# Symmetrised normalised adjacency applied to x, second adjacency product, residual, layer normalisation

A Trainium2 kernel in raw Bass, and a series of changes to it. Each change is traced through the code, then its result is given.

The kernel walks the 16 row blocks of `adj`: the tensor engine transposes the matching column tiles into PSUM, Vector adds them to the rows with `add_chunk`, and Pool accumulates column sums from which, with the row sums that `add_chunk` leaves in `part_sum`, `degrees` and `invert_root` make `dinv`. Scalar and Vector split each operand into a high and a low part, and `passes` multiplies them in three matmuls; panel 0 and the last four panels accumulate during the walk, and the other eleven are multiplied from `store`, which `mirror` and `store_mirrors` complete with the transposed tiles. The scaled results go into `z`, rearranged into 32-row strips. A second loop turns strips of `adj`, multiplies them by `z`, adds `x` and normalises each row block. Each engine has its own queue, and explicit semaphores order every exchange between queues.

## The reference

~~~python
import numpy as np
import jax
import jax.numpy as jnp
def _softmax(x, axis=-1):
    return jax.nn.softmax(x, axis=axis)
def _gelu(x):
    return jax.nn.gelu(x, approximate=True)
def _silu(x):
    return jax.nn.silu(x)
def _sigmoid(x):
    return jax.nn.sigmoid(x)
def _layernorm(x, axis=-1, eps=1e-05):
    m = jnp.mean(x, axis=axis, keepdims=True)
    v = jnp.var(x, axis=axis, keepdims=True)
    return (x - m) / jnp.sqrt(v + eps)
def _scatter_add(tgt, idx, src, axis=0):
    return tgt.at[idx].add(src)
def _segment_sum(src, seg, n):
    return jax.ops.segment_sum(src, seg, n)
kernel_name = 'mk_adj_resnorm_d1_adj_r2_fb550d'
def setup_inputs(seed: int=0):
    np.random.seed(seed)
    _w = jnp.asarray
    def _rec_inputs():
        import jax
        import jax.numpy as jnp
        _gk = jax.random.key(seed)
        x = 7.22e-05 + 1 * jax.random.normal(jax.random.fold_in(_gk, 1), (2048, 512), jnp.float32)
        _w = (1.0 + jnp.arange(2048, dtype=jnp.float32)) ** (-0.5)
        _w = _w / _w.mean()
        _pij = jnp.clip(0.000976562 * _w[:, None] * _w[None, :], 0.0, 1.0)
        _a = jax.random.uniform(jax.random.fold_in(_gk, 2), (2048, 2048)) < _pij
        _a = jnp.logical_or(_a, jnp.swapaxes(_a, -1, -2))
        _a = jnp.logical_or(_a, jnp.eye(2048, dtype=bool))
        _af = _a.astype(jnp.float32)
        _d = jnp.maximum(_af.sum(-1), 1.0) ** (-0.5)
        _af = _af * _d[..., :, None] * _d[..., None, :]
        adj = _af
        return (x, adj)
    x, adj = _rec_inputs()
    def _L0_gnn_setup():
        import jax, jax.numpy as jnp
        import numpy as np
        N = 4096
        D = 512
        def adjacent_mat(adj):
            adj = adj + jnp.eye(adj.shape[0], dtype=adj.dtype)
            deg = jnp.sum(adj, axis=1)
            dinv = jnp.where(deg > 0, deg ** (-0.5), 0.0).astype(adj.dtype)
            return dinv[:, None] * adj * dinv[None, :]
        key = jax.random.key(seed)
        k1, k2 = jax.random.split(key)
        x = jax.random.normal(k1, (N, D), dtype=jnp.float32)
        Coefficient2 = 1e-08 * jnp.ones((N, N), dtype=jnp.float32)
        A = jax.random.uniform(k2, (N, N), dtype=jnp.float32)
        return {'x': x, 'Coefficient2': Coefficient2, 'A': A}
    _L0_gnn_all = _L0_gnn_setup()
    _L0_gnn_in = {k: v for k, v in _L0_gnn_all.items() if k in ()}
    del _L0_gnn_all
    return {'x': x, 'adj': adj}
def reference(x, adj):
    import jax
    import jax.numpy as jnp
    def _L0_gnn_ref(x, Coefficient2, A):
        import jax, jax.numpy as jnp
        import numpy as np
        N = 4096
        D = 512
        def adjacent_mat(adj):
            adj = adj + jnp.eye(adj.shape[0], dtype=adj.dtype)
            deg = jnp.sum(adj, axis=1)
            dinv = jnp.where(deg > 0, deg ** (-0.5), 0.0).astype(adj.dtype)
            return dinv[:, None] * adj * dinv[None, :]
        A_c = jax.lax.stop_gradient(A)
        adj = adjacent_mat((A_c + A_c.T) * 0.5)
        y = Coefficient2 @ adj
        y = y @ x
        return y
    x = _layernorm(x + _L0_gnn_ref(x, adj, adj), axis=-1)
    return x
_drawn_inputs = setup_inputs
def setup_inputs(seed=0):
    import zlib
    import numpy as np
    out = dict(_drawn_inputs(seed))
    spreads = {}
    factors = {}
    for name, (base, spread) in spreads.items():
        noise = np.random.default_rng([zlib.crc32(name.encode()), seed]).standard_normal(out[name].shape)
        drawn = base * np.exp(spread * noise) if base else spread * noise
        out[name] = jnp.asarray(drawn.astype(out[name].dtype))
    for name, factor in factors.items():
        out[name] = (out[name] * factor).astype(out[name].dtype)
    return out
~~~

## The kernel

This version passes the check below.

~~~python
def build(nc, x, adj, out):
    from contextlib import ExitStack
    import concourse.bass as bass
    from concourse import mybir
    F32, F32R = mybir.dt.float32, mybir.dt.float32r
    ALU = mybir.AluOpType
    ACT = mybir.ActivationFunctionType
    AXIS = mybir.AxisListType
    P = 128
    N, D = x.shape
    NB = N // P
    G = 4
    NR = NB - G
    CB = 4
    NC = NB // CB
    S = 32
    NS = P // S
    SLOTS = 6
    KEPT = 4
    F = 4
    PANEL = NB * P * F
    LOT = G * P * F
    EPS = 1e-5
    TINY = 1e-30
    REST = [3, 2, 1] + list(range(NR - 1, G - 1, -1))
    MADE = list(range(NR, NB)) + [0] + REST
    GROUPS = [3, 0, 2, 1]
    a_rows = adj.rearrange("(b p) (n c) -> b p n c", p=P, c=P)
    a_cols = adj.rearrange("(k p) (m c) -> m p k c", p=P, c=P)
    a_strips = adj.rearrange("(m q u) (g s c) -> m s q u g c", u=NS, q=S, s=NS, c=P)
    x_rows = x.rearrange("(b p) d -> b p d", p=P)
    out_rows = out.rearrange("(b p) d -> b p d", p=P)
    ctx = ExitStack()
    with ctx:
        place = [1152]
        def at(name, shape, dt, offset):
            return nc.alloc_sbuf_tensor_at(name, shape, dt, offset=offset)
        def room(size):
            offset = place[0]
            place[0] += -(-size // 32) * 32
            return offset
        def sb(name, shape, dt):
            size = F
            for n in shape[1:]:
                size *= n
            return at(name, shape, dt, room(size))
        def sem(name):
            return ctx.enter_context(nc.semaphore(name))
        u_hi = sb("u_hi", [P, NB, D], F32R)
        u_lo_at = room(NB * D * F)
        u_lo = at("u_lo", [P, NB, D], F32R, u_lo_at)
        u_x = at("u_x", [P, NB, D], F32, u_lo_at)
        store_at = room((NR - 1) * PANEL)
        store = at("store", [P, NR - 1, NB, P], F32, store_at)
        store_lo = at("store_lo", [P, NR - 1, NB, P], F32R, store_at)
        w_hi_at = room(2 * PANEL)
        w_hi = at("w_hi", [P, 2, NB, P], F32R, w_hi_at)
        early_at = place[0]
        col_slots = [sb(f"col_slot{j}", [P, NB - 2 - j, P], F32) for j in range(3)]
        c0_at = room(PANEL)
        c0 = at("c0", [P, NB, P], F32, c0_at)
        c0_lo = at("c0_lo", [P, NB, P], F32R, c0_at)
        col_acc = sb("col_acc", [P, NB - 1, P], F32)
        lots_at = room(KEPT * 2 * LOT)
        lots_s, lots_r = [[at(f"lots_{name}{j}", [P, n, 2, G, P], dt, where) for j, (n, where) in
                           enumerate(((KEPT, lots_at), (SLOTS - KEPT, w_hi_at + PANEL)))]
                          for name, dt in (("s", F32), ("r", F32R))]
        w_next = at("w_next", [P, NB, P], F32R, early_at)
        x_res = at("x_res", [P, 2, D], F32, early_at)
        y_out = at("y_out", [P, 2, D], F32, early_at + 2 * D * F)
        z3_at = early_at + PANEL
        z0_at = z3_at + 2 * CB * D * F
        z_raw_at = z0_at + 2 * CB * D * F
        z_raw = at("z_raw", [P, 2, 2, D], F32R, z_raw_at)
        assert z_raw_at + 2 * 2 * D * F <= place[0]
        def panel_at(p):
            return store_at + (p - 1) * PANEL
        z = {g: at(f"z{g}", [P, 2, CB, D], F32R, where) for g, where in
             ((3, z3_at), (0, z0_at), (2, panel_at(2)), (1, panel_at(10)))}
        strips = [at(f"strips{j}", [P, NS, NC, P], F32, panel_at(p)) for j, p in enumerate((1, 9))]
        turned = [at(f"turned{j}", [P, NB, P], F32, panel_at(p)) for j, p in enumerate((8, 7))]
        w2_lo = [at(f"w2_lo{j}", [P, NB, P], F32R, panel_at(p)) for j, p in enumerate((6, 5))]
        ident = sb("ident", [P, P], F32)
        ident2 = sb("ident2", [P, P], F32)
        ones = sb("ones", [P, 1], F32)
        mhalf = sb("mhalf", [P, 1], F32)
        part_sum = sb("part_sum", [P, NB, 5], F32)
        row_sum = sb("row_sum", [P, NB], F32)
        deg = sb("deg", [P, NB], F32)
        deg_pos = sb("deg_pos", [P, NB], F32)
        deg_safe = sb("deg_safe", [P, NB], F32)
        deg_pow = sb("deg_pow", [P, NB], F32)
        dinv = sb("dinv", [P, NB], F32)
        dinv_half = sb("dinv_half", [P, NB], F32)
        stats = sb("stats", [P, 2, 6], F32)
        mean_var = sb("mean_var", [P, 2, 2], F32)
        var_eps = sb("var_eps", [P, 2], F32)
        rstd = sb("rstd", [P, 2], F32)
        ps = ctx.enter_context(nc.psum_tensor("ps", [P, 8, CB * P], F32))
        acc_last = [ps[:, m] for m in range(G)]
        acc_first = ps[:, G]
        csum = ps[:, G + 1]
        tp = [ps[:, n].rearrange("p (b c) -> p b c", c=P) for n in (G + 2, G + 3)]
        parked = [ps[:, m].rearrange("p (b c) -> p b c", c=P) for m in range(G)]
        acc_rest = [ps[:, G + 3], csum, ps[:, G + 2], ps[:, 0]]
        acc2 = [ps[:, 1], ps[:, 2]]
        s_const = sem("constants_made")
        s_ident = sem("ident_made")
        s_in = [sem(f"step_loaded{k}") for k in range(NB)]
        s_in0 = [sem(f"step0_half_loaded{h}") for h in range(2)]
        s_x = [sem(f"x_loaded{k}") for k in range(NB)]
        s_tc = sem("cols_transposed")
        s_add = sem("row_chunk_added")
        s_c0 = sem("col0_chunk_added")
        s_d0 = sem("col0_diag_added")
        s_diag = sem("store_diag_added")
        s_diagl = sem("lot_diag_added")
        s_tm = sem("row_mirrored_in_psum")
        s_mir = sem("mirror_stored")
        s_mhi = sem("corner_hi_ready")
        s_mlo = sem("corner_lo_ready")
        s_near = sem("next_col_acc_made")
        s_ca = sem("last_col_acc_made")
        s_cb = sem("col_acc_made")
        s_ones = sem("col_sum_in_psum")
        s_rsum = sem("row_summed")
        s_deg = sem("deg_made")
        s_safe = sem("deg_safe_made")
        s_pos = sem("deg_pos_made")
        s_pow = sem("deg_pow_made")
        s_dinv = sem("dinv_made")
        s_dhalf = sem("dinv_half_made")
        s_uh = sem("u_hi_ready")
        s_ul = sem("u_lo_ready")
        s_whi = sem("lot_hi_ready")
        s_wlo = sem("lot_lo_ready")
        s_p0hi = sem("panel0_hi_ready")
        s_p0lo = sem("panel0_lo_ready")
        s_prod = sem("step_multiplied")
        s_hi = sem("rest_hi_ready")
        s_lo = sem("rest_lo_ready")
        s_mm = sem("rest_panel_done")
        s_zh = sem("z_hi_ready")
        s_zl = sem("z_lo_ready")
        s_zstrip = [sem(f"z_in_strips{j}") for j in range(2)]
        s_row2 = [sem(f"strips_loaded{j}") for j in range(2)]
        s_at = sem("strips_turned")
        s_hi2 = sem("hi2_ready")
        s_lo2 = sem("lo2_ready")
        s_mm2 = sem("panel2_done")
        s_xres = [sem(f"xres_loaded{j}") for j in range(2)]
        s_res = sem("residual_added")
        s_stat = sem("stats_made")
        s_var = sem("var_made")
        s_veps = sem("var_eps_made")
        s_rstd = sem("rstd_made")
        s_y = sem("y_normalised")
        s_out = [sem(f"out_stored{j}") for j in range(2)]
        block = ctx.enter_context(nc.Block())
        def slot_of(k):
            return KEPT + k if k < SLOTS - KEPT else k % KEPT
        def lot(k, lots, part):
            j = slot_of(k)
            return lots[0][:, j, part] if j < KEPT else lots[1][:, j - KEPT, part]
        def lot_sum(k):
            return lot(k, lots_s, 0)
        def lot_lo(k):
            return lot(k, lots_r, 0)
        def lot_hi(k):
            return lot(k, lots_r, 1)
        def row(k, b0, b1):
            if b1 == 1:
                return c0[:, 0:1]
            if b0 >= NR:
                return lot_sum(k)[:, b0 - NR:b1 - NR]
            return store[:, b0 - 1:b1 - 1, k]
        def col(k, b0, b1):
            return c0[:, b0:b1] if k == 0 else col_slots[(k - 1) % 3][:, b0 - k - 1:b1 - k - 1]
        def chunks_of(k):
            if k == 0:
                return [(0, 1), (1, 5), (5, 9), (9, NR), (NR, NB)]
            return [(b, min(b + CB, NR)) for b in range(k, NR, CB)] + [(max(k, NR), NB)]
        def chunk_at(k):
            return sum(len(chunks_of(j)) for j in range(k))
        def mirrors_of(k):
            return [(i, max(b0, k + 1), b1) for i, (b0, b1) in enumerate(chunks_of(k)) if b1 > k + 1]
        def mirror_at(k):
            return sum(len(mirrors_of(j)) for j in range(1, min(k, NR)))
        MIRRORS = mirror_at(NR)
        FIRST = chunks_of(0)[1:]
        FIRST = [(0, FIRST[0][1])] + FIRST[1:]
        def first_group(k):
            return next(n for n, (b0, b1) in enumerate(FIRST) if b0 <= k < b1)
        def near_chunk(k):
            return chunk_at(k) + next(i for i, (b0, b1) in enumerate(chunks_of(k)) if b0 <= k + 1 < b1) + 1
        def last_part(k):
            return (max(k + 2, NR), NB) if k + 2 < NB else None
        def main_part(k):
            return (k + 2, NR) if k + 2 < NR else None
        def last_parts(k):
            return sum(last_part(j) is not None for j in range(k))
        def main_parts(k):
            return sum(main_part(j) is not None for j in range(k))
        def hi_of(n):
            return w_next if n == 1 else w_hi[:, (n + 1) % 2 if n == 0 else n % 2]
        def w_hi2(j):
            return w_hi[:, 1 - j]
        def place_of(m):
            return S * (m % CB), m // CB
        def z_before(n):
            return 64 * (n // 2)
        @block.sync
        def _(sp):
            def load_first():
                h = 9
                sp.dma_start(c0[:, 1:h], a_cols[0, :, 1:h]).then_inc(s_in0[0], 16)
                sp.dma_start(c0[:, 0:1], a_rows[0, :, 0:1]).then_inc(s_in0[0], 16)
                sp.dma_start(store[:, 0:h - 1, 0], a_rows[0, :, 1:h]).then_inc(s_in0[0], 16)
                sp.dma_start(c0[:, h:NB], a_cols[0, :, h:NB]).then_inc(s_in0[1], 16)
                sp.dma_start(store[:, h - 1:NR - 1, 0], a_rows[0, :, h:NR]).then_inc(s_in0[1], 16)
                sp.dma_start(lot_sum(0), a_rows[0, :, NR:NB]).then_inc(s_in0[1], 16)
                sp.dma_start(u_x[:, 0], x_rows[0]).then_inc(s_x[0], 16)
            def load_step(k):
                if k < NR:
                    sp.dma_start(store[:, k - 1:NR - 1, k], a_rows[k, :, k:NR]).then_inc(s_in[k], 16)
                if k < NB - 1:
                    if k > 3:
                        sp.wait_ge(s_tc, chunk_at(k - 2))
                    sp.dma_start(col(k, k + 1, NB), a_cols[k, :, k + 1:NB]).then_inc(s_in[k], 16)
                if k >= SLOTS:
                    sp.wait_ge(s_prod, k - KEPT + 1)
                b = max(k, NR)
                sp.dma_start(lot_sum(k)[:, b - NR:G], a_rows[k, :, b:NB]).then_inc(s_in[k], 16)
                sp.dma_start(u_x[:, k], x_rows[k]).then_inc(s_x[k], 16)
            def z_to_strips(n):
                part, g = place_of(MADE[n])
                sp.wait_ge(s_zl, n + 1)
                for t in (0, 2, 1, 3):
                    sp.dma_start(z[g][part:part + S, :, t].bitcast(F32),
                                 z_raw[S * t:S * t + S, n % 2].bitcast(F32)).then_inc(s_zstrip[n % 2], 16)
            def load_strips(q, j):
                for s in (0, 2, 1, 3):
                    sp.dma_start(strips[j][S * s:S * s + S], a_strips[q, s]).then_inc(s_row2[j], 16)
            load_first()
            for k in range(1, NB):
                load_step(k)
            for n in range(NB):
                z_to_strips(n)
                if n == 7:
                    sp.wait_ge(s_mm, 3)
                    load_strips(0, 0)
                if n == 10:
                    sp.wait_ge(s_mm, 6)
                    load_strips(1, 1)
                if n == 12:
                    for j in range(2):
                        sp.dma_start(x_res[:, j], x_rows[j]).then_inc(s_xres[j], 16)
            def next_panel(q, j):
                sp.wait_ge(s_at, NC * (q + 1))
                load_strips(q + 2, j)
                sp.wait_ge(s_res, q + 1)
                sp.dma_start(x_res[:, j], x_rows[q + 2]).then_inc(s_xres[j], 16)
                store_out(q, j)
            def store_out(q, j):
                sp.wait_ge(s_y, q + 1)
                sp.dma_start(out_rows[q], y_out[:, j]).then_inc(s_out[j], 16)
            with sp.Fori(0, NB // 2 - 1) as i:
                for j in range(2):
                    next_panel(2 * i + j, j)
            for j in range(2):
                store_out(NB - 2 + j, j)
            for j in range(2):
                sp.wait_ge(s_out[j], 16 * (NB // 2))
        @block.gpsimd
        def _(pool):
            nc.gpsimd.memset(ones[:], 1.0).then_inc(s_const, 1)
            nc.gpsimd.memset(ident[:], 0.0).then_inc(s_const, 1)
            nc.gpsimd.memset(ident2[:], 0.0).then_inc(s_const, 1)
            nc.gpsimd.memset(mhalf[:], -0.5).then_inc(s_const, 1)
            nc.gpsimd.memset(col_acc[:], 0.0).then_inc(s_const, 1)
            pool.wait_ge(s_const, 5)
            for t, v in ((ident, 1.0), (ident2, 2.0)):
                nc.gpsimd.affine_select(out=t[:], in_=t[:], compare_op=ALU.not_equal, fill=v, base=0,
                                        pattern=[[-1, P]], channel_multiplier=1).then_inc(s_ident, 1)
            pool.wait_ge(s_ident, 2)
            def accumulate(k, b0, b1, signal):
                nc.gpsimd.tensor_tensor(col_acc[:, b0 - 1:b1 - 1], col_acc[:, b0 - 1:b1 - 1], row(k, b0, b1),
                                        ALU.add).then_inc(signal, 1)
            def invert_root(k):
                pool.wait_ge(s_safe, k + 1)
                nc.gpsimd.tensor_tensor(deg_pow[:, k:k + 1], deg_safe[:, k:k + 1], mhalf[:],
                                        ALU.pow).then_inc(s_pow, 1)
                pool.wait_ge(s_pow, k + 1)
                pool.wait_ge(s_pos, k + 1)
                nc.gpsimd.tensor_tensor(dinv[:, k:k + 1], deg_pow[:, k:k + 1], deg_pos[:, k:k + 1],
                                        ALU.mult).then_inc(s_dinv, 1)
            for k in range(NB):
                if k < NB - 1:
                    if k >= 1:
                        pool.wait_ge(s_ca, last_parts(k))
                        pool.wait_ge(s_cb, main_parts(k))
                    pool.wait_ge(s_add, near_chunk(k))
                    accumulate(k, k + 1, k + 2, s_near)
                if last_part(k):
                    pool.wait_ge(s_add, chunk_at(k + 1))
                    accumulate(k, *last_part(k), s_ca)
                invert_root(k)
                if main_part(k):
                    accumulate(k, *main_part(k), s_cb)
                if 1 <= k < NR:
                    diag = store[:, k - 1, k]
                    nc.gpsimd.tensor_tensor(diag, diag, ident2[:], ALU.add).then_inc(s_diag, 1)
            def rstd_of(q, j):
                pool.wait_ge(s_veps, q + 1)
                nc.gpsimd.tensor_tensor(rstd[:, j:j + 1], var_eps[:, j:j + 1], mhalf[:], ALU.pow).then_inc(s_rstd, 1)
            with pool.Fori(0, NB // 2) as i:
                for j in range(2):
                    rstd_of(2 * i + j, j)
        @block.tensor
        def _(pe):
            def passes(out_, hi, lo, mov_hi, mov_lo, first, last):
                nc.tensor.matmul(out_, hi, mov_hi, start=first, stop=False)
                nc.tensor.matmul(out_, hi, mov_lo, start=False, stop=False)
                return nc.tensor.matmul(out_, lo, mov_hi, start=False, stop=last)
            def first_step():
                for i, (b0, b1) in enumerate(chunks_of(0)):
                    if i in (0, 3):
                        pe.wait_ge(s_in0[i // 3], 48)
                    if i >= 2:
                        pe.wait_ge(s_add, i - 1)
                    for b in range(b0, b1):
                        if i:
                            nc.tensor.transpose(parked[i - 1][:, b - b0], row(0, b, b + 1)[:, 0], ident[:])
                    for b in range(b0, b1):
                        last = nc.tensor.transpose(tp[i % 2][:, b - b0], c0[:, b], ident[:])
                    last.then_inc(s_tc, 1)
            def transpose_cols(k, i, b0, b1):
                pe.wait_ge(s_add, chunk_at(k) + i)
                if k > NR + 1:
                    pe.wait_ge(s_mlo, k - 1 - NR)
                for b in range(b0, b1):
                    src = row(k, b, b + 1) if b == k else col(k, b, b + 1)
                    last = nc.tensor.transpose(tp[0][:, b - b0], src[:, 0], ident[:])
                last.then_inc(s_tc, 1)
            def mirror(k, n, i, b0, b1):
                pe.wait_ge(s_add, chunk_at(k) + i + 1)
                if n:
                    pe.wait_ge(s_mir, n)
                for b in range(b0, b1):
                    last = nc.tensor.transpose(tp[1][:, b - b0], row(k, b, b + 1)[:, 0], ident[:])
                last.then_inc(s_tm, 1)
            def mirror_corner(k):
                pe.wait_ge(s_diagl, k - NR + 1)
                pe.wait_ge(s_add, chunk_at(k + 2))
                for b in range(k + 1, NB):
                    last = nc.tensor.transpose(tp[0][:, b - k - 1], row(k, b, b + 1)[:, 0], ident[:])
                last.then_inc(s_tm, 1)
            def col_sums(k):
                pe.wait_ge(s_near, k)
                pe.wait_ge(s_deg, k)
                nc.tensor.matmul(csum[:, k:k + 1], col_acc[:, k - 1], ones[:], start=True, stop=True).then_inc(s_ones, 1)
            def multiply_unit(k, m):
                if m == 0:
                    pe.wait_ge(s_ul, k + 1)
                    pe.wait_ge(s_wlo, k + 1)
                    if k == 0:
                        pe.wait_ge(s_c0, len(FIRST))
                    if k > NR:
                        pe.wait_ge(s_mlo, k - NR)
                if m < G:
                    last = passes(acc_last[m], lot_hi(k)[:, m], lot_lo(k)[:, m], u_hi[:, k], u_lo[:, k],
                                  k == 0, k == NB - 1)
                else:
                    pe.wait_ge(s_p0lo, first_group(k) + 1)
                    last = passes(acc_first, w_hi[:, 0, k], c0_lo[:, k], u_hi[:, k], u_lo[:, k],
                                  k == 0, k == NB - 1)
                    last.then_inc(s_prod, 1)
            def multiply_rest(n, tiles):
                p = REST[n]
                for t in tiles:
                    if n == 0 and t == 0:
                        pe.wait_ge(s_mir, MIRRORS)
                    if t % CB == 0:
                        pe.wait_ge(s_lo, NC * n + t // CB + 1)
                    last = passes(acc_rest[n % 4], hi_of(n)[:, t], store_lo[:, p - 1, t], u_hi[:, t], u_lo[:, t],
                                  t == 0, t == NB - 1)
                if t == NB - 1:
                    last.then_inc(s_mm, 1)
            pe.wait_ge(s_ident, 2)
            first_step()
            for k in range(1, NB):
                cols_left = list(enumerate(chunks_of(k)))
                mirrors_left = [(mirror_at(k - 1) + n, m) for n, m in enumerate(mirrors_of(k - 1))] if 2 <= k <= NR else []
                units_left = list(range(G + 1)) if k >= 2 else []
                pe.wait_ge(s_in[k], 16 * ((k < NR) + (k < NB - 1) + 1))
                summed = False
                while cols_left or mirrors_left or units_left:
                    if cols_left:
                        i, (b0, b1) = cols_left.pop(0)
                        transpose_cols(k, i, b0, b1)
                    if mirrors_left:
                        n, (i, b0, b1) = mirrors_left.pop(0)
                        mirror(k - 1, n, i, b0, b1)
                    if units_left:
                        multiply_unit(k - 2, units_left.pop(0))
                    if not summed:
                        col_sums(k)
                        summed = True
                if k > NR:
                    multiply_rest(0, range(CB * (k - NR - 1), CB * (k - NR)))
                    mirror_corner(k - 1)
            for m in range(G + 1):
                multiply_unit(NB - 2, m)
            multiply_rest(0, range(CB * (NB - NR - 1), NB - 2))
            for m in range(G + 1):
                multiply_unit(NB - 1, m)
            multiply_rest(0, range(NB - 2, NB))
            for n in range(1, len(REST)):
                if n == 2:
                    pe.wait_ge(s_mlo, G - 1)
                elif n > 2:
                    pe.wait_ge(s_zl, n + 2 if n > 3 else 1)
                multiply_rest(n, range(NB))
            def multiply2(q, j, ready=lambda i: None):
                for i, g in enumerate(GROUPS):
                    ready(i)
                    pe.wait_ge(s_lo2, NC * q + i + 1)
                    for t in range(CB):
                        last = passes(acc2[j], w_hi2(j)[:, CB * g + t], w2_lo[j][:, CB * g + t],
                                      z[g][:, 0, t], z[g][:, 1, t],
                                      i == 0 and t == 0, i == NC - 1 and t == CB - 1)
                last.then_inc(s_mm2, 1)
            def z_ready(i):
                for j in range(2):
                    pe.wait_ge(s_zstrip[j], 128 * (i + 1))
            multiply2(0, 0, z_ready)
            multiply2(1, 1)
            with pe.Fori(1, NB // 2) as i:
                for j in range(2):
                    q = 2 * i + j
                    pe.wait_ge(s_res, q - 1)
                    multiply2(q, j)
        @block.scalar
        def _(act):
            def lot_high(k):
                if k < NR:
                    act.wait_ge(s_add, chunk_at(k + 1))
                else:
                    act.wait_ge(s_diagl, k - NR + 1)
                b = max(k, NR) - NR
                nc.scalar.activation(lot_hi(k)[:, b:G], lot_sum(k)[:, b:G], ACT.Copy).then_inc(s_whi, 1)
            def store_mirrors(k):
                for n, (i, b0, b1) in enumerate(mirrors_of(k)):
                    act.wait_ge(s_tm, mirror_at(k) + n + 1)
                    nc.scalar.activation(store[:, k - 1, b0:b1], tp[1][:, 0:b1 - b0], ACT.Copy).then_inc(s_mir, 1)
            def corner_high(k):
                act.wait_ge(s_tm, MIRRORS + k - NR + 1)
                act.wait_ge(s_prod, NB - KEPT)
                j = slot_of(k + 1)
                nc.scalar.activation(lots_r[0][:, j:j + NB - 1 - k, 1, k - NR], tp[0][:, 0:NB - 1 - k],
                                     ACT.Copy).then_inc(s_mhi, 1)
            def first_high(n):
                act.wait_ge(s_c0, n + 1)
                if n == 0:
                    act.wait_ge(s_d0, 1)
                b0, b1 = FIRST[n]
                nc.scalar.activation(w_hi[:, 0, b0:b1], c0[:, b0:b1], ACT.Copy).then_inc(s_p0hi, 1)
            def u_high(k):
                act.wait_ge(s_x[k], 16)
                act.wait_ge(s_dinv, k + 1)
                nc.scalar.activation(u_hi[:, k], u_x[:, k], ACT.Copy, scale=dinv[:, k:k + 1]).then_inc(s_uh, 1)
            def rest_high(n, cs=range(NC)):
                if n == 0:
                    act.wait_ge(s_prod, SLOTS - KEPT)
                elif n == 1:
                    act.wait_ge(s_tc, chunk_at(NB))
                elif n == 2:
                    act.wait_ge(s_prod, NB)
                else:
                    act.wait_ge(s_mm, n - 1 if n > 3 else 1)
                act.wait_ge(s_mir, mirror_at(REST[0] + 1) if n == 0 else MIRRORS)
                act.wait_ge(s_diag, REST[0] if n == 0 else NR - 1)
                for c in cs:
                    nc.scalar.activation(hi_of(n)[:, CB * c:CB * c + CB], store[:, REST[n] - 1, CB * c:CB * c + CB],
                                         ACT.Copy).then_inc(s_hi, 1)
            def z_high(n, src):
                m = MADE[n]
                if n >= 2:
                    act.wait_ge(s_zstrip[n % 2], z_before(n))
                nc.scalar.activation(z_raw[:, n % 2, 0], src, ACT.Copy, scale=dinv_half[:, m:m + 1]).then_inc(s_zh, 1)
            def z_rest(n):
                act.wait_ge(s_mm, n + 1)
                z_high(G + 1 + n, acc_rest[n % 4])
            for k in range(NB):
                if 1 <= k - 1 < NR:
                    store_mirrors(k - 1)
                if k >= 1:
                    u_high(k - 1)
                if k > NR:
                    corner_high(k - 1)
                lot_high(k)
                if k < len(FIRST):
                    first_high(k)
                if NR - NC <= k < NR:
                    rest_high(0, range(k - NR + NC, k - NR + NC + 1))
            u_high(NB - 1)
            rest_high(1)
            act.wait_ge(s_prod, NB)
            act.wait_ge(s_dhalf, 1)
            z_high(0, acc_last[0])
            z_high(1, acc_last[1])
            rest_high(2)
            z_high(2, acc_last[2])
            z_high(3, acc_last[3])
            z_high(4, acc_first)
            z_rest(0)
            rest_high(3)
            z_rest(1)
            for n in range(2, len(REST) - 2):
                z_rest(n)
                rest_high(n + 2)
            def high2(q, j):
                act.wait_ge(s_mm2, q - 1)
                high2_chunks(q, j)
            def high2_chunks(q, j):
                for i, g in enumerate(GROUPS):
                    act.wait_ge(s_at, NC * q + i + 1)
                    nc.scalar.activation(w_hi2(j)[:, CB * g:CB * g + CB], turned[j][:, CB * g:CB * g + CB],
                                         ACT.Copy).then_inc(s_hi2, 1)
            z_rest(len(REST) - 2)
            high2_chunks(0, 0)
            z_rest(len(REST) - 1)
            high2_chunks(1, 1)
            with act.Fori(1, NB // 2) as i:
                for j in range(2):
                    high2(2 * i + j, j)
        @block.vector
        def _(dve):
            def add_chunk(k, i, b0, b1):
                dve.wait_ge(s_tc, chunk_at(k) + i + 1)
                w = row(k, b0, b1)
                bank = tp[i % 2 if k == 0 else 0]
                nc.vector.scalar_tensor_tensor(w, bank[:, 0:b1 - b0], 1.0, w, ALU.mult, ALU.add,
                                               accum_out=part_sum[:, k, i:i + 1]).then_inc(s_add, 1)
            def degrees(k):
                n = len(chunks_of(k))
                dve.wait_ge(s_add, chunk_at(k + 1))
                if n > 1:
                    nc.vector.tensor_reduce(row_sum[:, k:k + 1], part_sum[:, k, 0:n], AXIS.X, ALU.add).then_inc(s_rsum, 1)
                else:
                    nc.vector.tensor_scalar(row_sum[:, k:k + 1], part_sum[:, k, 0:1], 1.0, None, ALU.mult).then_inc(s_rsum, 1)
                dve.wait_ge(s_rsum, k + 1)
                if k == 0:
                    nc.vector.tensor_scalar(deg[:, 0:1], row_sum[:, 0:1], 0.5, None, ALU.mult).then_inc(s_deg, 1)
                else:
                    dve.wait_ge(s_ones, k)
                    nc.vector.tensor_scalar(deg[:, k:k + 1], csum[:, k:k + 1], row_sum[:, k:k + 1], 0.5, ALU.add,
                                            ALU.mult).then_inc(s_deg, 1)
                dve.wait_ge(s_deg, k + 1)
                nc.vector.tensor_scalar(deg_safe[:, k:k + 1], deg[:, k:k + 1], 1.0, TINY, ALU.add,
                                        ALU.max).then_inc(s_safe, 1)
                nc.vector.tensor_scalar(deg_pos[:, k:k + 1], deg[:, k:k + 1], -1.0, None, ALU.is_gt).then_inc(s_pos, 1)
            def add_col0(n):
                b0, b1 = chunks_of(0)[n + 1]
                nc.vector.tensor_tensor(c0[:, b0:b1], parked[n][:, 0:b1 - b0], c0[:, b0:b1], ALU.add).then_inc(s_c0, 1)
            def first_low(n):
                dve.wait_ge(s_p0hi, n + 1)
                b0, b1 = FIRST[n]
                nc.vector.tensor_tensor(c0_lo[:, b0:b1], c0[:, b0:b1], w_hi[:, 0, b0:b1], ALU.subtract).then_inc(s_p0lo, 1)
            def lot_low(k):
                dve.wait_ge(s_whi, k + 1)
                dve.wait_ge(s_ca, last_parts(k + 1))
                dve.wait_ge(s_near, min(k + 1, NB - 1))
                if 1 <= k < NR:
                    dve.wait_ge(s_tm, mirror_at(k + 1))
                elif NR <= k < NB - 1:
                    dve.wait_ge(s_tm, MIRRORS + k - NR + 1)
                b = max(k, NR) - NR
                nc.vector.tensor_tensor(lot_lo(k)[:, b:G], lot_sum(k)[:, b:G], lot_hi(k)[:, b:G],
                                        ALU.subtract).then_inc(s_wlo, 1)
            def corner_low(k):
                dve.wait_ge(s_mhi, k - NR + 1)
                j = slot_of(k + 1)
                slots = slice(j, j + NB - 1 - k)
                nc.vector.tensor_tensor(lots_r[0][:, slots, 0, k - NR], tp[0][:, 0:NB - 1 - k],
                                        lots_r[0][:, slots, 1, k - NR], ALU.subtract).then_inc(s_mlo, 1)
            def u_low(k):
                dve.wait_ge(s_uh, k + 1)
                nc.vector.scalar_tensor_tensor(u_lo[:, k], u_x[:, k], dinv[:, k:k + 1], u_hi[:, k],
                                               ALU.mult, ALU.subtract).then_inc(s_ul, 1)
            def rest_low(n, cs=range(NC)):
                dve.wait_ge(s_cb, main_parts(REST[0] if n == 0 else NB))
                dve.wait_ge(s_near, REST[0] if n == 0 else NB - 1)
                for c in cs:
                    dve.wait_ge(s_hi, NC * n + c + 1)
                    tiles = slice(CB * c, CB * c + CB)
                    nc.vector.tensor_tensor(store_lo[:, REST[n] - 1, tiles], store[:, REST[n] - 1, tiles],
                                            hi_of(n)[:, tiles], ALU.subtract).then_inc(s_lo, 1)
            def z_low(n, src):
                m = MADE[n]
                dve.wait_ge(s_zh, n + 1)
                nc.vector.scalar_tensor_tensor(z_raw[:, n % 2, 1], src, dinv_half[:, m:m + 1], z_raw[:, n % 2, 0],
                                               ALU.mult, ALU.subtract).then_inc(s_zl, 1)
            dve.wait_ge(s_ident, 2)
            for k in range(NB):
                for i, (b0, b1) in enumerate(chunks_of(k)):
                    add_chunk(k, i, b0, b1)
                degrees(k)
                if k == 0:
                    nc.vector.tensor_tensor(c0[:, 0], c0[:, 0], ident2[:], ALU.add).then_inc(s_d0, 1)
                    for n in range(len(FIRST)):
                        add_col0(n)
                if k >= NR:
                    diag = lot_sum(k)[:, k - NR]
                    nc.vector.tensor_tensor(diag, diag, ident2[:], ALU.add).then_inc(s_diagl, 1)
                if k > NR:
                    corner_low(k - 1)
                if k >= 1:
                    lot_low(k - 1)
                    u_low(k - 1)
                    if k - 1 < len(FIRST):
                        first_low(k - 1)
                if NR - NC <= k < NR:
                    rest_low(0, range(k - NR + NC, k - NR + NC + 1))
            lot_low(NB - 1)
            u_low(NB - 1)
            nc.vector.tensor_scalar(dinv_half[:], dinv[:], 0.5, None, ALU.mult).then_inc(s_dhalf, 1)
            rest_low(1)
            z_low(0, acc_last[0])
            z_low(1, acc_last[1])
            rest_low(2)
            z_low(2, acc_last[2])
            z_low(3, acc_last[3])
            z_low(4, acc_first)
            def z_rest(n):
                z_low(G + 1 + n, acc_rest[n % 4])
            def turn(q, i, j):
                g = GROUPS[i]
                nc.vector.transpose(turned[j][:, CB * g:CB * g + CB].rearrange("p t (q u) -> p u t q", u=NS),
                                    strips[j][:, :, g].rearrange("p u (t b) -> p u t b", b=S)).then_inc(s_at, 1)
            def low2(q, i, j):
                dve.wait_ge(s_hi2, NC * q + i + 1)
                tiles = slice(CB * GROUPS[i], CB * GROUPS[i] + CB)
                nc.vector.tensor_tensor(w2_lo[j][:, tiles], turned[j][:, tiles], w_hi2(j)[:, tiles],
                                        ALU.subtract).then_inc(s_lo2, 1)
            z_rest(0)
            rest_low(3)
            z_rest(1)
            for n in range(2, len(REST) - 2):
                z_rest(n)
                rest_low(n + 2)
                if n >= len(REST) - 4:
                    q = n - (len(REST) - 4)
                    dve.wait_ge(s_row2[q], 64)
                    dve.wait_ge(s_mm, n + 1)
                    for i in range(NC):
                        turn(q, i, q)
            z_rest(len(REST) - 2)
            for i in range(NC):
                low2(0, i, 0)
            z_rest(len(REST) - 1)
            for i in range(NC):
                low2(1, i, 1)
            def panel2(q, i, j):
                dve.wait_ge(s_row2[j], 64 * i + 64)
                dve.wait_ge(s_lo2, NC * (q - 1))
                turn(q, 0, j)
                dve.wait_ge(s_mm2, q - 1)
                for c in range(1, NC):
                    turn(q, c, j)
                    low2(q, c - 1, j)
                low2(q, NC - 1, j)
            def finish(q, i, j, again):
                dve.wait_ge(s_xres[j], 16 * i + 16)
                if again:
                    dve.wait_ge(s_out[j], 16 * i)
                dve.wait_ge(s_mm2, q + 1)
                nc.vector.tensor_tensor(y_out[:, j], acc2[j], x_res[:, j], ALU.add).then_inc(s_res, 1)
                dve.wait_ge(s_res, q + 1)
                nc.vector.bn_stats(stats[:, j], y_out[:, j]).then_inc(s_stat, 1)
                dve.wait_ge(s_ident, 2)
                dve.wait_ge(s_stat, q + 1)
                nc.vector.bn_aggr(mean_var[:, j], stats[:, j]).then_inc(s_var, 1)
                dve.wait_ge(s_var, q + 1)
                nc.vector.tensor_scalar(var_eps[:, j:j + 1], mean_var[:, j, 1:2], EPS, None,
                                        ALU.add).then_inc(s_veps, 1)
                dve.wait_ge(s_rstd, q + 1)
                nc.vector.tensor_scalar(y_out[:, j], y_out[:, j], mean_var[:, j, 0:1], rstd[:, j:j + 1],
                                        ALU.subtract, ALU.mult).then_inc(s_y, 1)
            finish(0, 0, 0, False)
            panel2(2, 1, 0)
            finish(1, 0, 1, False)
            with dve.Fori(1, NB // 2 - 1) as i:
                for j in range(2):
                    q = 2 * i + j
                    panel2(q + 1, i + j, 1 - j)
                    finish(q, i, j, True)
            panel2(NB - 1, NB // 2 - 1, 1)
            finish(NB - 2, NB // 2 - 1, 0, True)
            finish(NB - 1, NB // 2 - 1, 1, True)
def kernel(x, adj):
    import numpy as np
    import concourse.bacc as bacc
    from concourse import mybir
    from concourse.bass_utils import run_bass_kernel_spmd
    nc = bacc.Bacc("TRN2", target_bir_lowering=False, num_devices=1, dynamic_dma_scratch_size=1024)
    arrays = {"x": np.ascontiguousarray(x), "adj": np.ascontiguousarray(adj)}
    aps = [nc.dram_tensor(n, a.shape, mybir.dt.float32, kind="ExternalInput").ap() for n, a in arrays.items()]
    out = nc.dram_tensor("out", arrays["x"].shape, mybir.dt.float32, kind="ExternalOutput").ap()
    build(nc, *aps, out)
    return run_bass_kernel_spmd(nc, [arrays], core_ids=[0]).results[0]["out"]
~~~

## The check

Each version is built for the chip and then run in the instruction-level simulator with its race detector on. The run must end, and the outputs must be finite and agree with the reference within bounds. A version can fail by a data race (a PSUM bank conflict among them), a semaphore race, a deadlock, NaN or inf, wrong values, a read of memory that it has not written, or a refusal by the build. The simulator fills memory that was never written with NaN and refuses most reads of bytes that still belong to an earlier tile.

## Change 1, to the kernel above

~~~diff
--- before.py
+++ after.py
@@ -201,6 +201,12 @@
             return sum(last_part(j) is not None for j in range(k))
         def main_parts(k):
             return sum(main_part(j) is not None for j in range(k))
+        def done_by(k):
+            if k < 2 or k >= NR:
+                return (G + 1) * max(k, 0)
+            return (G + 1) * k - 3
+        def bank_of(k, i):
+            return i % 2 if k < 2 else 0
         def hi_of(n):
             return w_next if n == 1 else w_hi[:, (n + 1) % 2 if n == 0 else n % 2]
         def w_hi2(j):
@@ -301,10 +307,9 @@
                         pool.wait_ge(s_cb, main_parts(k))
                     pool.wait_ge(s_add, near_chunk(k))
                     accumulate(k, k + 1, k + 2, s_near)
+                invert_root(k)
                 if last_part(k):
-                    pool.wait_ge(s_add, chunk_at(k + 1))
                     accumulate(k, *last_part(k), s_ca)
-                invert_root(k)
                 if main_part(k):
                     accumulate(k, *main_part(k), s_cb)
                 if 1 <= k < NR:
~~~

This change moves `invert_root(k)` ahead of the `last_part` accumulation on the Pool queue, drops that accumulation's own wait on `s_add`, and adds two helpers, `done_by` and `bank_of`. Two things are to be checked: whether every chunk of `row(k)` has been added before the `s_ca` accumulation reads it, and whether the waits on `s_safe`, `s_near` and `s_ca` across engines form no cycle.

`degrees(k)` opens with `dve.wait_ge(s_add, chunk_at(k + 1))`, and the `deg_safe` write behind it raises `s_safe` to k + 1. `chunk_at(k + 1)` counts every chunk of rows 0 to k: 5 for row 0, 9 with row 1, 41 with row 15. `invert_root(k)` waits for `s_safe` at k + 1 on the Pool queue, so once Pool passes it, all additions to `row(k)` have completed. The `s_ca` accumulation, which reads from column `max(k + 2, NR)`, now stands behind that wait, and so does the `s_cb` one.

`degrees(k)` also needs `s_ones` at k from `col_sums(k)`, which waits for `s_near` at k. Pool raises that at the head of its step k - 1, before `invert_root(k - 1)`, having needed `s_safe` only up to k - 1. In Vector's step k, `lot_low(k - 1)` awaits `s_ca` at `last_parts(k)`; Pool needs `s_safe` at k for it, raised in Vector's step k - 1. Each of these waits is met by work queued earlier, so no circle closes.

Verdict: it passes the check.

Result: the version passed the check.

## Change 2, to the kernel above

~~~diff
--- before.py
+++ after.py
@@ -183,7 +183,8 @@
         def chunk_at(k):
             return sum(len(chunks_of(j)) for j in range(k))
         def mirrors_of(k):
-            return [(i, max(b0, k + 1), b1) for i, (b0, b1) in enumerate(chunks_of(k)) if b1 > k + 1]
+            parts = [(i, max(b0, k + 1), b1) for i, (b0, b1) in enumerate(chunks_of(k)) if b1 > k + 1]
+            return parts[-1:] + parts[:-1]
         def mirror_at(k):
             return sum(len(mirrors_of(j)) for j in range(1, min(k, NR)))
         MIRRORS = mirror_at(NR)
~~~

This change rotates the list returned by `mirrors_of`, so that the last chunk of each row is mirrored first and the others follow in order. Two things are to be checked: whether `mirror` and `store_mirrors` pair each `s_tm` and `s_mir` count with the same chunk of `tp[1]`, and whether the `s_add` count that the first mirror awaits can be reached while the tensor queue stands there.

`mirror` on the tensor queue and `store_mirrors` on Scalar both enumerate `mirrors_of`. For row 1 the list is now `(3, 12, 16)`, `(0, 2, 5)`, `(1, 5, 9)`, `(2, 9, 12)`, with counts 0 to 3 on both sides. The copy awaits `s_tm` at `mirror_at(k) + n + 1` before it reads `tp[1]`, and the next `mirror` awaits `s_mir` at its own n before it refills `tp[1]`; b0 and b1 come from the same entry. `mirror_at` uses only list lengths, so the row sums that `lot_low` and `rest_high` await, and the total of 31, are unchanged.

The first mirror of tensor step k awaits `s_add` at `chunk_at(k - 1) + i + 1` with i the last index of row k - 1, which equals `chunk_at(k)`. The loop pops a `transpose_cols` before it pops a mirror, and for chunk 0 that call has already waited for `s_add` at `chunk_at(k)`. In step 2 both numbers are 9. The mirror's wait is therefore met on arrival, and the row's other mirrors ask for smaller counts.

Verdict: it passes the check.

Result: the version passed the check.

## Change 3, on top of change 1

~~~diff
--- before.py
+++ after.py
@@ -183,7 +183,8 @@
         def chunk_at(k):
             return sum(len(chunks_of(j)) for j in range(k))
         def mirrors_of(k):
-            return [(i, max(b0, k + 1), b1) for i, (b0, b1) in enumerate(chunks_of(k)) if b1 > k + 1]
+            parts = [(i, max(b0, k + 1), b1) for i, (b0, b1) in enumerate(chunks_of(k)) if b1 > k + 1]
+            return parts[-1:] + parts[:-1]
         def mirror_at(k):
             return sum(len(mirrors_of(j)) for j in range(1, min(k, NR)))
         MIRRORS = mirror_at(NR)
@@ -340,12 +341,12 @@
                         last = nc.tensor.transpose(tp[i % 2][:, b - b0], c0[:, b], ident[:])
                     last.then_inc(s_tc, 1)
             def transpose_cols(k, i, b0, b1):
-                pe.wait_ge(s_add, chunk_at(k) + i)
+                pe.wait_ge(s_add, chunk_at(k) + i - (k == 1 and i > 0))
                 if k > NR + 1:
                     pe.wait_ge(s_mlo, k - 1 - NR)
                 for b in range(b0, b1):
                     src = row(k, b, b + 1) if b == k else col(k, b, b + 1)
-                    last = nc.tensor.transpose(tp[0][:, b - b0], src[:, 0], ident[:])
+                    last = nc.tensor.transpose(tp[bank_of(k, i)][:, b - b0], src[:, 0], ident[:])
                 last.then_inc(s_tc, 1)
             def mirror(k, n, i, b0, b1):
                 pe.wait_ge(s_add, chunk_at(k) + i + 1)
@@ -393,12 +394,13 @@
                     last.then_inc(s_mm, 1)
             pe.wait_ge(s_ident, 2)
             first_step()
+            units = [(j, m) for j in range(NB) for m in range(G + 1)]
             for k in range(1, NB):
                 cols_left = list(enumerate(chunks_of(k)))
                 mirrors_left = [(mirror_at(k - 1) + n, m) for n, m in enumerate(mirrors_of(k - 1))] if 2 <= k <= NR else []
-                units_left = list(range(G + 1)) if k >= 2 else []
+                units_left = units[done_by(k - 1):done_by(k)]
                 pe.wait_ge(s_in[k], 16 * ((k < NR) + (k < NB - 1) + 1))
-                summed = False
+                first = True
                 while cols_left or mirrors_left or units_left:
                     if cols_left:
                         i, (b0, b1) = cols_left.pop(0)
@@ -406,20 +408,19 @@
                     if mirrors_left:
                         n, (i, b0, b1) = mirrors_left.pop(0)
                         mirror(k - 1, n, i, b0, b1)
-                    if units_left:
-                        multiply_unit(k - 2, units_left.pop(0))
-                    if not summed:
+                    if units_left and (units_left[0][0] < k - 1 or k > NR or not cols_left and not mirrors_left):
+                        multiply_unit(*units_left.pop(0))
+                    if first:
                         col_sums(k)
-                        summed = True
+                        if k > NR:
+                            mirror_corner(k - 1)
+                        first = False
                 if k > NR:
                     multiply_rest(0, range(CB * (k - NR - 1), CB * (k - NR)))
-                    mirror_corner(k - 1)
-            for m in range(G + 1):
-                multiply_unit(NB - 2, m)
-            multiply_rest(0, range(CB * (NB - NR - 1), NB - 2))
-            for m in range(G + 1):
-                multiply_unit(NB - 1, m)
-            multiply_rest(0, range(NB - 2, NB))
+            multiply_rest(0, range(CB * (NB - NR - 1), NB - 1))
+            for unit in units[done_by(NB - 1):]:
+                multiply_unit(*unit)
+            multiply_rest(0, range(NB - 1, NB))
             for n in range(1, len(REST)):
                 if n == 2:
                     pe.wait_ge(s_mlo, G - 1)
@@ -454,8 +455,8 @@
                     act.wait_ge(s_diagl, k - NR + 1)
                 b = max(k, NR) - NR
                 nc.scalar.activation(lot_hi(k)[:, b:G], lot_sum(k)[:, b:G], ACT.Copy).then_inc(s_whi, 1)
-            def store_mirrors(k):
-                for n, (i, b0, b1) in enumerate(mirrors_of(k)):
+            def store_mirrors(k, n0, n1):
+                for n, (i, b0, b1) in list(enumerate(mirrors_of(k)))[n0:n1]:
                     act.wait_ge(s_tm, mirror_at(k) + n + 1)
                     nc.scalar.activation(store[:, k - 1, b0:b1], tp[1][:, 0:b1 - b0], ACT.Copy).then_inc(s_mir, 1)
             def corner_high(k):
@@ -498,17 +499,20 @@
                 z_high(G + 1 + n, acc_rest[n % 4])
             for k in range(NB):
                 if 1 <= k - 1 < NR:
-                    store_mirrors(k - 1)
-                if k >= 1:
+                    store_mirrors(k - 1, 0, 1)
+                if 1 <= k <= NR:
                     u_high(k - 1)
+                if 1 <= k - 1 < NR:
+                    store_mirrors(k - 1, 1, NC)
                 if k > NR:
                     corner_high(k - 1)
                 lot_high(k)
+                if k >= NR:
+                    u_high(k)
                 if k < len(FIRST):
                     first_high(k)
                 if NR - NC <= k < NR:
                     rest_high(0, range(k - NR + NC, k - NR + NC + 1))
-            u_high(NB - 1)
             rest_high(1)
             act.wait_ge(s_prod, NB)
             act.wait_ge(s_dhalf, 1)
@@ -608,8 +612,13 @@
                                                ALU.mult, ALU.subtract).then_inc(s_zl, 1)
             dve.wait_ge(s_ident, 2)
             for k in range(NB):
+                n = len(chunks_of(k))
                 for i, (b0, b1) in enumerate(chunks_of(k)):
                     add_chunk(k, i, b0, b1)
+                    if 1 <= k < NR and i == min(1, n - 2):
+                        lot_low(k - 1)
+                    if 1 <= k < NR and i == min(2, n - 2):
+                        u_low(k - 1)
                 degrees(k)
                 if k == 0:
                     nc.vector.tensor_tensor(c0[:, 0], c0[:, 0], ident2[:], ALU.add).then_inc(s_d0, 1)
@@ -620,15 +629,17 @@
                     nc.vector.tensor_tensor(diag, diag, ident2[:], ALU.add).then_inc(s_diagl, 1)
                 if k > NR:
                     corner_low(k - 1)
-                if k >= 1:
+                if k >= NR:
                     lot_low(k - 1)
+                if k == NR:
                     u_low(k - 1)
-                    if k - 1 < len(FIRST):
-                        first_low(k - 1)
+                if k >= NR:
+                    u_low(k)
+                if 1 <= k <= len(FIRST):
+                    first_low(k - 1)
                 if NR - NC <= k < NR:
                     rest_low(0, range(k - NR + NC, k - NR + NC + 1))
             lot_low(NB - 1)
-            u_low(NB - 1)
             nc.vector.tensor_scalar(dinv_half[:], dinv[:], 0.5, None, ALU.mult).then_inc(s_dhalf, 1)
             rest_low(1)
             z_low(0, acc_last[0])
~~~

This change rotates `mirrors_of`, alternates transpose banks in step 1, reschedules `multiply_unit` and `mirror_corner`, and moves `lot_low` and `u_low` between the `add_chunk` calls. Two things are to be checked: whether `add_chunk` reads the bank of `tp` that `transpose_cols` filled for every chunk, and whether the `s_tm` count that `lot_low` awaits can be reached before the remaining chunks of the row are added.

`bank_of(1, i)` is `i % 2`, so in step 1 `transpose_cols` puts chunks 0 and 2 in `tp[0]` and chunks 1 and 3 in `tp[1]`. `add_chunk` still selects `tp[i % 2 if k == 0 else 0]`, which is `tp[0]` for all four. With `chunk_at(1)` = 5, the tensor queue starts chunk 2 once `s_add` reaches 5 + 2 - 1 = 6, when only chunk 0 of the row is added. Vector starts chunk 1 once `s_tc` reaches 7 and reads `tp[0]`, while the transposes of chunk 2 may be writing it; no semaphore orders the two. The Trainium skill's page "PSUM — Partial Sum Buffer" states that the hardware does not arbitrate such a pair, so a chip is harmed too.

After chunk 1 of row 2, `lot_low(1)` awaits `s_tm` at `mirror_at(2)` = 4. The fourth mirror of row 1 is queued behind `transpose_cols` for chunk 3, which awaits `s_add` at 9 + 3 = 12, and Vector has raised it to 11. That circle is a second fault, but it lies in step 2, and the unordered bank accesses of step 1 come first.

Verdict: it fails with a data race.

Result: the version failed with a data race.

~~~text
PsumBankConflict: PSUM bank conflict (core 0): DVE READ(ps) and the earlier PE WRITE(ps) both use PSUM bank 6, partitions 0-31, and nothing orders them: the earlier instruction is PE instruction #43 and engine DVE is only synchronized with PE instructions through #40. Two engines may not access one 2048-byte PSUM bank within the same 32-partition quadrant at the same time, reads included and whether or not their bytes overlap (here partitions 0-127 on PE and 0-127 on DVE): the bank is one single-ported RAM per partition and the hardware does not arbitrate. On trn2 the NEFF runs to completion and NRT reports TRAINIUM_NC_ERROR_TYPE_PSUM_COLLISION (NRT_EXEC_COMPLETED_WITH_ERR, code 1004), a colliding read can return corrupted data and a colliding Activation or DVE write is mostly dropped; measured for every pairing of a PE write, an Activation read or write and a DVE read or write in one block, clean across quadrants and across banks. Order the two with a semaphore wait, or put them on different banks. (neuron-cc's scheduler fences such pairs, in a pass concourse does not run; Tile serializes the accesses to each PSUM bank.)
[cut]
~~~

## Change 4, on top of change 1

~~~diff
--- before.py
+++ after.py
@@ -183,7 +183,8 @@
         def chunk_at(k):
             return sum(len(chunks_of(j)) for j in range(k))
         def mirrors_of(k):
-            return [(i, max(b0, k + 1), b1) for i, (b0, b1) in enumerate(chunks_of(k)) if b1 > k + 1]
+            parts = [(i, max(b0, k + 1), b1) for i, (b0, b1) in enumerate(chunks_of(k)) if b1 > k + 1]
+            return parts[-1:] + parts[:-1]
         def mirror_at(k):
             return sum(len(mirrors_of(j)) for j in range(1, min(k, NR)))
         MIRRORS = mirror_at(NR)
@@ -340,12 +341,12 @@
                         last = nc.tensor.transpose(tp[i % 2][:, b - b0], c0[:, b], ident[:])
                     last.then_inc(s_tc, 1)
             def transpose_cols(k, i, b0, b1):
-                pe.wait_ge(s_add, chunk_at(k) + i)
+                pe.wait_ge(s_add, chunk_at(k) + i - (k == 1 and i > 0))
                 if k > NR + 1:
                     pe.wait_ge(s_mlo, k - 1 - NR)
                 for b in range(b0, b1):
                     src = row(k, b, b + 1) if b == k else col(k, b, b + 1)
-                    last = nc.tensor.transpose(tp[0][:, b - b0], src[:, 0], ident[:])
+                    last = nc.tensor.transpose(tp[bank_of(k, i)][:, b - b0], src[:, 0], ident[:])
                 last.then_inc(s_tc, 1)
             def mirror(k, n, i, b0, b1):
                 pe.wait_ge(s_add, chunk_at(k) + i + 1)
@@ -393,12 +394,21 @@
                     last.then_inc(s_mm, 1)
             pe.wait_ge(s_ident, 2)
             first_step()
+            units = [(j, m) for j in range(NB) for m in range(G + 1)]
             for k in range(1, NB):
                 cols_left = list(enumerate(chunks_of(k)))
                 mirrors_left = [(mirror_at(k - 1) + n, m) for n, m in enumerate(mirrors_of(k - 1))] if 2 <= k <= NR else []
-                units_left = list(range(G + 1)) if k >= 2 else []
+                units_left = units[done_by(k - 1):done_by(k)]
                 pe.wait_ge(s_in[k], 16 * ((k < NR) + (k < NB - 1) + 1))
-                summed = False
+                if k > NR:
+                    t = CB * (k - NR - 1)
+                    cols_left = []
+                    transpose_cols(k, 0, *chunks_of(k)[0])
+                    col_sums(k)
+                    multiply_rest(0, [t])
+                    mirror_corner(k - 1)
+                    multiply_rest(0, range(t + 1, t + CB))
+                first = k <= NR
                 while cols_left or mirrors_left or units_left:
                     if cols_left:
                         i, (b0, b1) = cols_left.pop(0)
@@ -406,20 +416,15 @@
                     if mirrors_left:
                         n, (i, b0, b1) = mirrors_left.pop(0)
                         mirror(k - 1, n, i, b0, b1)
-                    if units_left:
-                        multiply_unit(k - 2, units_left.pop(0))
-                    if not summed:
+                    if units_left and (units_left[0][0] < k - 1 or not cols_left and not mirrors_left):
+                        multiply_unit(*units_left.pop(0))
+                    if first:
                         col_sums(k)
-                        summed = True
-                if k > NR:
-                    multiply_rest(0, range(CB * (k - NR - 1), CB * (k - NR)))
-                    mirror_corner(k - 1)
-            for m in range(G + 1):
-                multiply_unit(NB - 2, m)
-            multiply_rest(0, range(CB * (NB - NR - 1), NB - 2))
-            for m in range(G + 1):
-                multiply_unit(NB - 1, m)
-            multiply_rest(0, range(NB - 2, NB))
+                        first = False
+            multiply_rest(0, range(CB * (NB - NR - 1), NB - 1))
+            for unit in units[done_by(NB - 1):]:
+                multiply_unit(*unit)
+            multiply_rest(0, range(NB - 1, NB))
             for n in range(1, len(REST)):
                 if n == 2:
                     pe.wait_ge(s_mlo, G - 1)
@@ -454,8 +459,8 @@
                     act.wait_ge(s_diagl, k - NR + 1)
                 b = max(k, NR) - NR
                 nc.scalar.activation(lot_hi(k)[:, b:G], lot_sum(k)[:, b:G], ACT.Copy).then_inc(s_whi, 1)
-            def store_mirrors(k):
-                for n, (i, b0, b1) in enumerate(mirrors_of(k)):
+            def store_mirrors(k, n0, n1):
+                for n, (i, b0, b1) in list(enumerate(mirrors_of(k)))[n0:n1]:
                     act.wait_ge(s_tm, mirror_at(k) + n + 1)
                     nc.scalar.activation(store[:, k - 1, b0:b1], tp[1][:, 0:b1 - b0], ACT.Copy).then_inc(s_mir, 1)
             def corner_high(k):
@@ -498,17 +503,20 @@
                 z_high(G + 1 + n, acc_rest[n % 4])
             for k in range(NB):
                 if 1 <= k - 1 < NR:
-                    store_mirrors(k - 1)
-                if k >= 1:
+                    store_mirrors(k - 1, 0, 1)
+                if 1 <= k <= NR:
                     u_high(k - 1)
+                if 1 <= k - 1 < NR:
+                    store_mirrors(k - 1, 1, NC)
                 if k > NR:
                     corner_high(k - 1)
                 lot_high(k)
+                if k >= NR:
+                    u_high(k)
                 if k < len(FIRST):
                     first_high(k)
                 if NR - NC <= k < NR:
                     rest_high(0, range(k - NR + NC, k - NR + NC + 1))
-            u_high(NB - 1)
             rest_high(1)
             act.wait_ge(s_prod, NB)
             act.wait_ge(s_dhalf, 1)
@@ -544,7 +552,7 @@
             def add_chunk(k, i, b0, b1):
                 dve.wait_ge(s_tc, chunk_at(k) + i + 1)
                 w = row(k, b0, b1)
-                bank = tp[i % 2 if k == 0 else 0]
+                bank = tp[bank_of(k, i)]
                 nc.vector.scalar_tensor_tensor(w, bank[:, 0:b1 - b0], 1.0, w, ALU.mult, ALU.add,
                                                accum_out=part_sum[:, k, i:i + 1]).then_inc(s_add, 1)
             def degrees(k):
@@ -620,15 +628,17 @@
                     nc.vector.tensor_tensor(diag, diag, ident2[:], ALU.add).then_inc(s_diagl, 1)
                 if k > NR:
                     corner_low(k - 1)
-                if k >= 1:
+                if k >= NR:
                     lot_low(k - 1)
+                if k == NR:
                     u_low(k - 1)
-                    if k - 1 < len(FIRST):
-                        first_low(k - 1)
+                if k >= NR:
+                    u_low(k)
+                if 1 <= k <= len(FIRST):
+                    first_low(k - 1)
                 if NR - NC <= k < NR:
                     rest_low(0, range(k - NR + NC, k - NR + NC + 1))
             lot_low(NB - 1)
-            u_low(NB - 1)
             nc.vector.tensor_scalar(dinv_half[:], dinv[:], 0.5, None, ALU.mult).then_inc(s_dhalf, 1)
             rest_low(1)
             z_low(0, acc_last[0])
~~~

This change rotates `mirrors_of`, selects banks with `bank_of` in step 1, reorders tensor work through `units` and `done_by`, and rearranges the `u_high`, `lot_low` and `u_low` calls. Two things are to be checked: whether `s_prod` can reach the count `corner_high` awaits before the tensor queue waits on `s_mlo`, and whether `lot_low` and `u_low` run once for every step that `multiply_unit` awaits.

`corner_high` awaits `s_prod` at `NB - KEPT` = 12. `done_by(NR)` is 5 × 12 = 60, so the units of steps 0 to 11 are queued by the end of tensor step 12, while the first wait on `s_mlo` is in `transpose_cols` of step 14. The queue order serves that count; it remains that each unit must get its operands.

In tensor step 1 `units_left` is `units[0:5]`, and `multiply_unit(0, 0)` is taken when `cols_left` is empty, with four chunks transposed and `s_tc` at 9. It waits for `s_ul` at 1. On Vector, `u_low` is called under `k == NR` and `k >= NR`, for steps 11 to 15: five calls for sixteen steps, the first in Vector step 12. `lot_low` also keeps five, but its `s_wlo` is awaited after `s_ul`.

Vector ends step 1 with `first_low(0)` and enters `add_chunk(2, 0)`, which awaits `s_tc` at 9 + 1 = 10. That transpose belongs to tensor step 2, queued behind `multiply_unit(0, 0)`. The tensor queue waits for Vector step 12, Vector waits for tensor step 2, and neither moves.

Verdict: it deadlocks.

Result: the version deadlocked.

~~~text
DeadlockException: Deadlock detected!
simulate(): machine quiescent with 13 timeline(s) still parked — deadlock:
  Core 0: PE waits for DVE, DVE waits for PE.
  The program has branches, so an instruction said to be still to come may never run.
  Core 0: PE is stuck at I-633 (EventSemaphore, just before kernel.py:328): u_lo_ready (Sem158) is 0 and must be >= 1. DVE I-2699 (TensorScalarPtr, kernel.py:602) would add 1, but comes 99 instructions after I-2525, where DVE is stuck; 4 more instructions would add to it.
  Core 0: DVE is stuck at I-2525 (TensorScalarPtr, kernel.py:556): cols_transposed (Sem136) is 9 and must be >= 10. PE I-655 (Matmult, kernel.py:349) would add 1, but comes 20 instru
~~~
